# A change to a kernel

A Trainium2 kernel in raw Bass. Each change is traced through the code before it is run; then its result is given, and at the end why.

## The inputs

The reference program's inputs, by name, type and shape:

~~~text
L0_attn_inp: float32 [4, 2048, 512]
L0_attn_W_in: float32 [512, 2048]
L0_attn_conv_w: float32 [4, 1, 1024]
L0_attn_conv_b: float32 [1024]
L0_attn_W_x: float32 [1024, 32]
L0_attn_W_dt: float32 [1024, 1024]
L0_attn_b_dt: float32 [1024]
L0_attn_W_out: float32 [1024, 512]
L0_attn_A: float32 [1024, 16]
L0_attn_D: float32 [1024]
L0_ffn_W_r: float32 [512, 512]
L0_ffn_W_k: float32 [512, 512]
L0_ffn_W_v: float32 [512, 512]
L0_ffn_mu_r: float32 [512]
L0_ffn_mu_k: float32 [512]
~~~

## The kernel

This version passes the check below. Parts that the changes do not touch are left out, as marked.

~~~python
from contextlib import ExitStack
import concourse.bass as bass
from concourse import mybir
F32 = mybir.dt.float32
F32R = mybir.dt.float32r
ALU = mybir.AluOpType
ACT = mybir.ActivationFunctionType
P = 128
BATCH, SEQ, DM = 4, 2048, 512
DI, DS, KC = 1024, 16, 4
EPS = 1e-5
NB = DM // P
ND = DI // P
# ... lines 14 to 18 left out
T = 256
TJ = T // P
TH = T + PAD_L + PAD_R
MC = SEQ // T
SG = 4
SD = 2
NG = DS // SG
NU = NG * ND
# ... lines 27 to 31 left out
NA = 3
NP = 2
ROW = SEQ + PAD_L + PAD_R
def ffn_phase(nc, name, x_in, w_r, w_k, w_v, mu_r, mu_k, out, ahead, hT_pad=None):
# ... lines 36 to 38 left out
    with ExitStack() as ctx:
        def sb(n, shape, dt=F32):
            return ctx.enter_context(nc.sbuf_tensor(f"{name}_{n}", shape, dt))
        def sem(n):
            return ctx.enter_context(nc.semaphore(f"{name}_{n}"))
        ident = sb("ident", [P, P])
# ... lines 45 to 79 left out
        s_id = sem("ident_made")
# ... lines 81 to 127 left out
        def groups(nth, of=range(NB)):
# ... lines 129 to 191 left out
        def _(pool):
            nc.gpsimd.memset(ident[:, :], 0.0).then_inc(s_id, 1)
            nc.gpsimd.memset(half[:, :], -0.5).then_inc(s_id, 1)
            pool.wait_ge(s_id, 2)
            nc.gpsimd.affine_select(out=ident[:, :], in_=ident[:, :], compare_op=ALU.not_equal, fill=1.0,
                                    base=0, pattern=[[-1, P]], channel_multiplier=1).then_inc(s_id, 1)
# ... lines 198 to 230 left out
        def _(act):
            def copy_weights(nth, of=range(NB)):
                for g, n, o in groups(nth, of):
                    act.wait_ge(s_wt, g + 1)
                    nc.scalar.activation(w_hi[:, n, o, :], ps_t[o % 2][:, :], ACT.Copy).then_inc(s_wh, 1)
            def first_high_xk():
                for f in range(NB):
                    act.wait_ge(s_mk, f + 1)
                    nc.scalar.activation(xk_hi[:, f, :], mix[:, f, :], ACT.Copy).then_inc(s_hi0, 1)
            def copy_xhT(i, slot, seq_start):
                if not (isinstance(i, int) and i < 2):
                    act.wait_ge(s_xr, i - 1)
                if seq_start:
                    nc.scalar.activation(xhT[:, slot, :, 0], ident[:, 0:NB], ACT.Copy, scale=0.0).then_inc(s_prev, 1)
                else:
                    act.wait_ge(s_tc, NB * i)
                    nc.scalar.activation(xhT[:, slot, :, 0], xhT[:, 1 - slot, :, FT], ACT.Copy).then_inc(s_prev, 1)
                for f in range(NB):
                    act.wait_ge(s_t, NB * i + f + 1)
                    nc.scalar.activation(xhT[:, slot, f, 1:FT + 1], ps_t[f % 2][:, :], ACT.Copy).then_inc(s_tc, 1)
            def high_xk(i):
# ... lines 252 to 254 left out
                nc.scalar.activation(xk_hi[:, :, :], mix[:, :, :], ACT.Copy).then_inc(s_hi, 1)
            def high_xr(i):
# ... lines 257 to 259 left out
                nc.scalar.activation(xr_hi[:, :, :], mix[:, :, :], ACT.Copy).then_inc(s_hi, 1)
            def copy_k(i, tiles=range(NB)):
                for d in tiles:
# ... lines 263 to 267 left out
                    nc.scalar.activation(ka_hi[:, d, :], ka[:, d, :], ACT.Copy).then_inc(s_relu, 1)
            def copy_r(i, tiles):
                if not (isinstance(i, int) and i == 0):
                    act.wait_ge(s_x1, FJ * i)
                for j in tiles:
                    act.wait_ge(s_kr, 2 * NB * i + NB + j + 1)
                    nc.scalar.activation(rt[:, j, :], ps_kr[j % 2][:, :], ACT.Tanh, scale=0.5).then_inc(s_kre, 1)
            def second_norm(i, c):
                act.wait_ge(s_nb, i + 1)
                for j in range(FJ):
                    nc.scalar.activation(h2[:, j, :], x[c][:, j, :], ACT.Identity, bias=shift2[:, j:j + 1],
                                         scale=rstd[:, 1, j:j + 1]).then_inc(s_h2, 1)
            def add_second_norm(i, c):
                for j in range(FJ):
                    ins = nc.scalar.activation(x[c][:, j, :], x[c][:, j, :], ACT.Identity, bias=shift2[:, j:j + 1],
                                               scale=gain2[:, j:j + 1])
                ins.then_inc(s_xs, 1)
            def copy_h2T(i, blocks):
                for f in blocks:
                    act.wait_ge(s_t2, NB * i + f + 1)
                    nc.scalar.activation(h2T[:, f, 0:FT], ps_t[f % 2][:, :], ACT.Copy).then_inc(s_t2c, 1)
            def prologue():
                act.wait_ge(s_id, 3)
# ... lines 291 to 451 left out
        def _(pe):
            M = nc.tensor
            def turn_weights(nth, of=range(NB)):
                for g, n, c in groups(nth, of):
# ... lines 456 to 461 left out
                    for o in range(NB):
                        ins = M.transpose(ps_t[c % 2][:, o * P:(o + 1) * P],
                                          w_nat[n][:, o, c * P:(c + 1) * P], ident[:, :])
                    ins.then_inc(s_wt, 1)
            def turn(i, src, ready, done, copied_before, blocks=range(NB)):
                pe.wait_ge(ready, FJ * (i + 1))
                for f in blocks:
                    copied_before(f)
                    for j in range(FJ):
                        ins = M.transpose(ps_t[f % 2][:, j * P:(j + 1) * P], src[:, j, f * P:(f + 1) * P], ident[:, :])
# ... lines 472 to 497 left out
            def split_product(ps, terms):
                last = len(terms) - 1
                for n, (a_hi, a_lo, b_hi, b_lo) in enumerate(terms):
                    M.matmul(ps, a_hi, b_lo, start=(n == 0), stop=False)
                    M.matmul(ps, a_hi, b_hi, start=False, stop=False)
                    ins = M.matmul(ps, a_lo, b_hi, start=False, stop=(n == last))
# ... lines 504 to 531 left out
            def prologue():
                pe.wait_ge(s_id, 3)
# ... lines 534 to 542 left out
            def w_in_means(half):
                for c in range(2 * half, 2 * half + 2):
                    if half:
                        pe.wait_ge(s_cen, c - 1)
                    for f in range(NB):
                        ins = M.matmul(ps_kr[c % 2][:, :], mean_w[:, :], ahead.w_in[:, f, 512 * c:512 * (c + 1)],
# ... lines 549 to 573 left out
def mixer_phase(nc, hT_pad, xs_in, ahead, w_dt, w_out, w_k, mu_r, mu_k, bc_dram, out):
    xs_v = xs_in.rearrange("b (c j p) d -> (b c) p j d", c=MC, p=P)
    out_v = out.rearrange("b (c j p) d -> (b c) p j d", c=MC, p=P)
    LAST = BATCH * MC - 1
    with ExitStack() as ctx:
        def sb(n, shape):
            return ctx.enter_context(nc.sbuf_tensor(f"mx_{n}", shape, F32))
        def sem(n):
            return ctx.enter_context(nc.semaphore(f"mx_{n}"))
        ident = sb("ident", [P, P])
        w_in_sb, w_x_sb = ahead.w_in, ahead.w_x
        w_dt_sb = sb("w_dt", [P, ND, DI])
        w_out_sb = sb("w_out", [P, ND, DM])
        cw, cb, bdt, d_sb, a_sb = ahead.cw, ahead.cb, ahead.bdt, ahead.d, ahead.a
        hst = sb("hst", [P, ND, DS])
        hT = [ahead.hT0, sb("hT1", [P, NB, TH])]
        u = sb("u", [P, 2, ND, T])
        en = sb("en", [P, 2, T])
        dl = sb("dl", [P, NL, T])
        du = sb("du", [P, 2, T])
        gy = sb("gy", [P, 2, ND, T])
        bs = sb("bs", [P, NG, SG, T])
        cs = sb("cs", [P, NG, SG, T])
        bc = sb("bc", [2 * DS, T])
        dbu = sb("dbu", [P, NM, SG, T])
        hc = sb("hc", [P, NC, SD, T])
        hx = sb("hx", [P, NX2, SD, T])
        hp = sb("hp", [P, NH, SG - SD, T])
# ... lines 602 to 610 stand in the diff
        ps_m = [ctx.enter_context(nc.psum_tensor(f"mx_ps_m{n}", [P, 512], F32)) for n in range(NP)]
        s_id = sem("ident_made")
        s_wv = ahead.s_wv
        s_wdt = sem("w_dt_loaded")
        s_wo = sem("w_out_loaded")
        s_ht = [ahead.s_h0, sem("hT_loaded1")]
        s_pi = sem("input_in_psum")
        s_pz = sem("gate_in_psum")
        s_pb = sem("bc_in_psum")
        s_pd = sem("dt_in_psum")
        s_po = sem("out_steps_summed")
        s_c0 = sem("conv_tap0")
        s_cv = sem("conv_steps")
        s_cq = sem("conv_ready")
        s_u = sem("u_ready")
        s_bc = sem("bc_copied")
        s_bcd = sem("bc_stored")
        s_bl = [sem(f"b_loaded{n}") for n in range(NG)]
        s_cl = [sem(f"c_loaded{n}") for n in range(NG)]
        s_abs = sem("dt_abs")
        s_rl = sem("dt_relu")
        s_en = sem("dt_exp")
        s_sp = sem("dt_log")
        s_dl = sem("delta_ready")
# ... lines 635 to 643 stand in the diff
        s_kd = sem("psum_state_kept")
        s_st = sem("sbuf_state_kept")
        s_m2 = sem("psum_states_times_c")
        s_m2x = sem("second_psum_states_times_c")
        s_rcx = sem("second_psum_states_summed")
        s_kdx = sem("second_psum_state_kept")
        s_pr = sem("sbuf_states_times_c")
        s_rc = sem("psum_states_summed")
        s_r = sem("sbuf_states_summed")
        s_zc = sem("z_copied")
        s_zs = sem("z_silu")
        s_yt = sem("y_token_major_copied")
        s_yd = sem("skip_in_psum")
        s_yb = sem("y_turned_back")
        s_g = sem("gated")
        s_x = sem("xs_loaded")
        s_bz = sem("bc_cleared")
        s_ri = sem("residual_in_psum")
        s_o = sem("out_ready")
        s_out = ahead.s_x2
        block = ctx.enter_context(nc.Block())
        IN_AT = [NG * b - NU - 9 for b in range(ND)]
        GATE_AT = [NG * b - 11 for b in range(ND)]
        BC_AT, CLEAR = [-10], -1
        DU_AT = [NG * b - 2 for b in range(ND)]
        SB = ND // 2
        DT_AT = [NG * b - 8 for b in range(ND)]
        U_SILU_AT = [SB * NG * k - NU + 5 for k in range(ND // SB)]
        Z_SILU_AT = [SB * NG * k + 5 for k in range(ND // SB)]
        YT_AT = [NG * b + NG + 5 for b in range(ND)]
        BACK_AT = [NG * b + NG + 5 for b in range(ND)]
        YG_AT = [NG * b + NG + 6 for b in range(ND)]
        OUT_AT = [NU - 6, NU - 2, NU + 2, NU + 10, NU + 13, NU + 14, NU + 15, NU + 18]
        OUT_PARTS = len(OUT_AT) // TJ
        LAST_OUT_AT = [24, 26]
        RES_AT = [NU - 7, NU + 12]
        EVAC_AT = [NU + 12, NU + 20]
        TAPS, ZCOPY, COPY = 1, 1, 2
        RELU, EXP, LOG, ADD = 2, 2, 3, 5
        KEEP_LAG, SUMC_LAG, SUM_LAG = 1, 3, 4
        TIMES = list(range(0, NU - NG, 2)) + list(range(NU - NG, NU))
        TIMES_AT = [n + 4 if n < NU - NG else n + 3 for n in TIMES]
        EARLIEST = IN_AT[0]
        DA_BANK = [p % NA for p in range(2 * NU - 1)] + [1]
        ALL_IN_PSUM = ()
# ... lines 689 to 697 stand in the diff
        def extra(n):
            return sum(m < n for m in ALL_IN_PSUM)
        def step_to(n):
            k = 1
            while n - k in ALL_IN_PSUM:
                k += 1
            return k
        def last_in_sbuf(n):
            while n % NU in ALL_IN_PSUM:
                n -= 1
            return n
        def is0(i):
            return isinstance(i, int) and i == 0
        def due(units, n, i, lag=0):
            shifts = [s for s in (2, 1, 0, -1) if not isinstance(i, int) or 0 <= i + s <= LAST]
            return [(b, s) for s in shifts for b, at in enumerate(units) if at + lag == n - NU * s]
        def due_before(units, n, lag=0):
            return [(b, c) for c in (1, 0) for b, at in enumerate(units) if at + lag + NU * c == n]
        def due_after(units, n, lag=0):
            return [b for b, at in enumerate(units) if at + lag == NU + n]
        def y_sum(b):
            return ps_y[b % 2][:, 0:T]
        def on_pe(p):
            return p % 2 == 0 and p // 2 % NG == ON_PE
        def du_bank(c, b):
            return ps_c if isinstance(c, int) and c == LAST and b >= ND - 2 else ps_m[b % 2]
        def m_bank(b):
            return ps_m[b % 2]
        def in_bank(b):
            return ps_m[(b + 1) % 2]
        def over_chunks(eng, prologue, body, epilogue=None):
            if prologue:
                prologue()
            for c in range(MC):
                body(c, c % 2, c == 0)
            with eng.Fori(1, BATCH - 1) as b:
                for c in range(MC):
                    body(MC * b + c, c % 2, c == 0)
            for c in range(MC):
                body(MC * (BATCH - 1) + c, c % 2, c == 0)
            if epilogue:
                epilogue()
        @block.sync
        def _(sp):
            def load_hT(b, c, par):
                sp.dma_start(hT[par][:, :, :], hT_pad[:, :, bass.ds(ROW * b + T * c, TH)]).then_inc(s_ht[par], 16)
            def spread(g, dst, done, first):
                rows = bc_dram[first + SG * g:first + SG * (g + 1), :].rearrange("s t -> (s t)")
                sp.dma_start(dst[:, g].rearrange("p s t -> p (s t)"),
                             rows.unsqueeze(0).to_broadcast([P, SG * T])).then_inc(done[g], 16)
            def store_bc(i):
                sp.wait_ge(s_bc, 16 * (i + 1))
                sp.dma_start(bc_dram[:, :], bc[:, :]).then_inc(s_bcd, 16)
            def load_bT():
                for k in range(SD):
                    sp.dma_start(bT[:, k, :], bc_dram[S_PE + k, :].rearrange("(j p) -> p j", p=P),
                                 allow_slow_non_contiguous=True).then_inc(s_bt, 16)
            def store_out(i):
                sp.wait_ge(s_o, TJ * (i + 1))
                sp.dma_start(out_v[i], xo[:, :, :]).then_inc(s_out, 16)
            def chunk(i, par, b_next, c_next):
                sp.wait_ge(s_pz, ND * (i + 1))
                if not (isinstance(i, int) and i + 2 > LAST):
                    load_hT(b_next, c_next, par)
                if not is0(i):
                    store_out(i - 1)
                    sp.wait_ge(s_out, 16 * i)
                    sp.dma_start(xo[:, :, :], xs_v[i]).then_inc(s_x, 16)
                store_bc(i + 1)
                sp.wait_ge(s_bcd, 16 * (i + 2))
                load_bT()
                for g in range(NG):
                    sp.wait_ge(s_m1, NU * i + NU - NG + g + 1)
                    spread(g, bs, s_bl, 0)
                for g in range(NG):
                    sp.wait_ge(s_m2, NU * i + NU - NG + g + 1)
                    sp.wait_ge(s_pr, NU * i + NU - NG + g + 1)
                    spread(g, cs, s_cl, DS)
            load_hT(0, 1, 1)
            sp.dma_start(w_dt_sb[:, :, :], w_dt.rearrange("(f p) n -> p f n", p=P)).then_inc(s_wdt, 16)
            sp.dma_start(w_out_sb[:, :, :], w_out.rearrange("(f p) n -> p f n", p=P)).then_inc(s_wo, 16)
            sp.wait_ge(ahead.s_out, 16 * BATCH * FC)
            sp.wait_ge(ahead.s_ht, 2 * BATCH * 16 + 16 * BATCH * FC)
            sp.dma_start(xo[:, :, :], xs_v[0]).then_inc(s_x, 16)
            store_bc(0)
            sp.wait_ge(s_bcd, 16)
            load_bT()
            for g in range(NG):
                spread(g, bs, s_bl, 0)
                spread(g, cs, s_cl, DS)
                if g < 2:
                    sp.wait_ge(s_bl[g], 16)
            def last_pair(b):
                for par in range(2):
                    chunk(MC * b + MC - 2 + par, par, b + 1, par)
            for par in range(2):
                chunk(par, par, 0, 2 + par)
            with sp.Fori(1, MC // 2 - 1) as c2:
                for par in range(2):
                    chunk(2 * c2 + par, par, 0, 2 * c2 + 2 + par)
            last_pair(0)
            with sp.Fori(1, BATCH - 1) as b:
                with sp.Fori(0, MC // 2 - 1) as c2:
                    for par in range(2):
                        chunk(MC * b + 2 * c2 + par, par, b, 2 * c2 + 2 + par)
                last_pair(b)
            for c in range(MC - 1):
                chunk(MC * (BATCH - 1) + c, c % 2, BATCH - 1, c + 2)
            sp.wait_ge(s_pz, ND * (LAST + 1))
            sp.dma_start(ahead.tokens(0), out.rearrange("b (c j p) d -> (b c) p j d", c=FC, p=P)[0]).then_inc(ahead.s_x0, 16)
            sp.dma_start(ahead.tokens(1), w_k.rearrange("(o p) c -> p o c", p=P)).then_inc(ahead.s_wk, 16)
            for n, m in enumerate((mu_r, mu_k)):
                sp.dma_start(ahead.mu[:, n, :], m.rearrange("(o p) -> p o", p=P),
                             allow_slow_non_contiguous=True).then_inc(ahead.s_mu, 16)
            store_out(LAST - 1)
            sp.wait_ge(s_out, 16 * LAST)
            sp.dma_start(xo[:, :, :], xs_v[LAST]).then_inc(s_x, 16)
            store_out(LAST)
        @block.gpsimd
        def _(pool):
            G = nc.gpsimd
            G.memset(ident[:, :], 0.0).then_inc(s_id, 1)
            pool.wait_ge(s_id, 1)
            G.affine_select(out=ident[:, :], in_=ident[:, :], compare_op=ALU.not_equal, fill=1.0,
                            base=0, pattern=[[-1, P]], channel_multiplier=1).then_inc(s_id, 1)
# ... lines 823 to 826 left out
            def times_b(i, n, k):
                b, g = divmod(n, NG)
# ... lines 829 to 833 left out
                if not (is0(i) and n < NM):
                    pool.wait_ge(s_sc, 2 * NU * i + 2 * (n - NM + 2))
                skip = SD if on_pe(2 * n) else 0
# ... lines 837 to 842 left out
            def times_c_sbuf(c, n):
                b, g = divmod(n, NG)
# ... lines 845 to 850 left out
                G.tensor_tensor(h, h, cs[:, g:g + k, SD:SG, :], ALU.mult).then_inc(s_pr, k - 1 + step_to(n))
            def delta_u(c, cp, b):
                pool.wait_ge(s_dl, ND * c + b + 1)
                G.tensor_tensor(du[:, b % 2, :], dl[:, b % NL, :], u[:, cp, b, :], ALU.mult).then_inc(s_du, 1)
            def prologue():
                for n in range(EARLIEST, 0):
                    for b, c in due_before(DT_AT, n, ADD):
                        add_log(c, b)
                    for b, c in due_before(DU_AT, n):
                        delta_u(c, c, b)
            def body(i, par, first):
                for n in range(NU):
                    if is0(i) and n < 2:
# ... lines 864 to 866 left out
                    for bb, s in due(DU_AT, n, i):
                        delta_u(i + s, (par + s) % 2, bb)
                    for m, s in due(TIMES_AT, n, i):
                        times_c(i + s, TIMES[m])
                    for bb, s in due(DT_AT, n, i, ADD):
                        add_log(i + s, bb)
# ... lines 873 to 878 left out
        def _(act):
            A = nc.scalar
            def first_tap(c, cp, b):
# ... lines 882 to 884 left out
                A.activation(u[:, cp, b, :], in_bank(b)[:, 0:T], ACT.Identity, bias=cb[:, b:b + 1],
                             scale=cw[:, 0, b:b + 1]).then_inc(s_c0, 1)
            def silu_u(c, cp, k):
                q = u[:, cp, SB * k:SB * (k + 1), :]
                act.wait_ge(s_cq, ND * c + SB * (k + 1))
                A.activation(q, q, ACT.Silu).then_inc(s_u, SB)
            def copy_y(c, b):
                act.wait_ge(s_r, NU * c + NG * (b + 1))
                A.activation(yt[:, b % 2, :], y_sum(b), ACT.Copy).then_inc(s_yt, 1)
            def skip(c, cp, b):
                act.wait_ge(s_u, ND * (c + 1))
                act.wait_ge(s_yt, ND * c + (b + 1))
                A.activation(y_sum(b), u[:, cp, b, :], ACT.Copy, scale=d_sb[:, b:b + 1]).then_inc(s_yd, 1)
            def copy_z(c, cp, b):
                act.wait_ge(s_pz, ND * c + (b + 1))
                if b == 0 and not (isinstance(c, int) and c < 2):
                    act.wait_ge(s_po, TJ * (c - 1))
                A.activation(gy[:, cp, b, :], m_bank(b)[:, 0:T], ACT.Copy).then_inc(s_zc, 1)
            def silu_z(c, cp, k):
                q = gy[:, cp, SB * k:SB * (k + 1), :]
                act.wait_ge(s_zc, ND * c + SB * (k + 1))
                A.activation(q, q, ACT.Silu).then_inc(s_zs, SB)
            def residual(c, j):
                act.wait_ge(s_x, 16 * (c + 1))
                if j == 0:
                    act.wait_ge(s_bc, 16 * (c + 2))
                else:
                    act.wait_ge(s_o, TJ * c + j)
                A.activation(ps_c[:, :], xo[:, j, :], ACT.Copy).then_inc(s_ri, 1)
            def copy_out(c, j):
                act.wait_ge(s_po, TJ * c + (j + 1))
                A.activation(xo[:, j, :], ps_c[:, :], ACT.Copy).then_inc(s_o, 1)
            def clear_bc(c):
                if not (isinstance(c, int) and c < 2):
                    act.wait_ge(s_o, TJ * (c - 1))
                A.activation(ps_c[0:2 * DS, 0:T], w_x_sb[0:2 * DS, :, :].rearrange("p k n -> p (k n)"), ACT.Copy,
                             scale=0.0).then_inc(s_bz, 1)
            def copy_bc(c):
                act.wait_ge(s_pb, c + 1)
                if not is0(c):
                    act.wait_ge(s_bcd, 16 * c)
                A.activation(bc[:, :], ps_c[0:2 * DS, 0:T], ACT.Copy).then_inc(s_bc, 16)
            def relu(c, b):
                act.wait_ge(s_pd, ND * c + (b + 1))
                if not (is0(c) and b < 2):
                    act.wait_ge(s_dl, ND * c + (b - 1))
                A.activation(en[:, b % 2, :], m_bank(b)[:, 0:T], ACT.Abs, bias=bdt[:, b:b + 1]).then_inc(s_abs, 1)
                A.activation(dl[:, b % NL, :], m_bank(b)[:, 0:T], ACT.Relu, bias=bdt[:, b:b + 1]).then_inc(s_rl, 1)
            def exp_neg(c, b):
                act.wait_ge(s_abs, ND * c + (b + 1))
                A.activation(en[:, b % 2, :], en[:, b % 2, :], ACT.Exp, scale=-1.0).then_inc(s_en, 1)
# ... lines 936 to 954 stand in the diff
                dst = da_sb if on_pe(p) else ps_da[DA_BANK[p]]
                for k in range(SD):
                    s = SG * g + SD * half + k
                    ins = A.activation(dst[:, k, :], dl[:, b % NL, :], ACT.Exp, scale=a_sb[:, b, s:s + 1])
                ins.then_inc(s_da, 1)
            def keep(c, n):
                if in_psum(2 * n + 1):
                    return
                b, g = divmod(n, NG)
                act.wait_ge(s_sc, 2 * (NU * c + n + 1))
                A.activation(hst[:, b, SG * g + SD:SG * (g + 1)], hp[:, n % NH, :, T - 1], ACT.Copy).then_inc(s_st, step_to(n))
            def before(p):
                return max(q for q in range(p - 2 * NU, p) if DA_BANK[q % (2 * NU)] == DA_BANK[p])
            def bank_scanned(i, p):
                if not is0(i) or before(p) >= 0:
                    act.wait_ge(s_sc, 2 * NU * i + (before(p) + 1))
            def keep_psum(i, p):
                m = before(p)
                if is0(i) and m < 0:
                    return
                n = m // 2
                b, g = divmod(n % NU, NG)
                if m % 2 == 0:
                    act.wait_ge(s_m2, NU * i + (n + 1))
                    A.activation(hst[:, b, SG * g:SG * g + SD], ps_da[DA_BANK[p]][:, :, T - 1], ACT.Copy).then_inc(s_kd, 1)
                    act.wait_ge(s_kd, NU * i + (n + 1))
                else:
                    act.wait_ge(s_m2x, NE * i + extra(n) + 1)
                    A.activation(hst[:, b, SG * g + SD:SG * (g + 1)], ps_da[DA_BANK[p]][:, :, T - 1], ACT.Copy).then_inc(s_kdx, 1)
# ... lines 984 to 990 stand in the diff
                        copy_bc(c)
                    for b, c in due_before(IN_AT, n, TAPS):
                        if not (b == 0 and c == 1):
                            first_tap(c, c, b)
                    if n == DT_AT[0] + RELU:
                        A.preload_act_table_set("natural_log_exp_and_others")
                    for b, c in due_before(DT_AT, n, RELU):
                        relu(c, b)
                        if b == 0:
                            exp_neg(c, b)
                            log(c, b)
                            first_tap(1, 1, 0)
                    for b, c in due_before(GATE_AT, n, ZCOPY):
                        copy_z(c, c, b)
                    for b, c in due_before(BC_AT, n, CLEAR):
                        clear_bc(c)
                    for b, c in due_before(DT_AT, n, EXP):
                        if b > 0:
                            exp_neg(c, b)
                    for b, c in due_before(DT_AT, n, LOG):
                        if b > 0:
# ... lines 1012 to 1019 stand in the diff
                        silu_z(c, c, k)
                    if due_before(Z_SILU_AT, n):
                        A.preload_act_table_set("natural_log_exp_and_others")
            def body(i, par, first):
                for n in range(NU):
                    b, g = divmod(n, NG)
                    if g == 0:
                        act.wait_ge(s_dl, ND * i + b + 1)
                    for half in range(2):
                        p = 2 * n + half
                        if on_pe(p):
                            pass
                        elif in_psum(before(p)):
                            keep_psum(i, p)
                            decay(i, p)
                        else:
                            bank_scanned(i, p)
                            decay(i, p)
                        if half == 0:
                            for bb, s in due(DT_AT, n, i, RELU):
                                relu(i + s, bb)
                            for bb, s in due(IN_AT, n, i, TAPS):
                                first_tap(i + s, (par + s) % 2, bb)
# ... lines 1043 to 1050 stand in the diff
                        keep(i, n - KEEP_LAG)
                    elif not is0(i):
                        keep(i - 1, NU + n - KEEP_LAG)
                    for bb, s in due(GATE_AT, n, i, ZCOPY):
                        copy_z(i + s, (par + s) % 2, bb)
                    for bb, s in due(BC_AT, n, i, CLEAR):
                        clear_bc(i + s)
                    for bb, s in due(BC_AT, n, i, COPY):
                        copy_bc(i + s)
                    for j, s in due(EVAC_AT, n, i):
                        copy_out(i + s, j)
                    for j, s in due(RES_AT, n, i):
                        if not (isinstance(i, int) and i + s == LAST):
                            residual(i + s, j)
                    for bb, s in due(DT_AT, n, i, EXP):
# ... lines 1066 to 1073 stand in the diff
                            silu_z(i + s, (par + s) % 2, k)
                        for k, s in due(U_SILU_AT, n, i):
                            silu_u(i + s, (par + s) % 2, k)
                        A.preload_act_table_set("natural_log_exp_and_others")
            def epilogue():
                for n in range(NU):
                    if n < KEEP_LAG:
                        keep(LAST, NU + n - KEEP_LAG)
                    for b in due_after(YT_AT, n):
                        copy_y(LAST, b)
                        skip(LAST, LAST % 2, b)
            over_chunks(act, prologue, body, epilogue)
        @block.vector
        def _(dve):
            V = nc.vector
            def weights():
                dve.wait_ge(s_wv, 16 * 6)
            def conv(c, cp, b, step):
                q = u[:, cp, b, :]
                if step == 1:
                    dve.wait_ge(s_c0, ND * c + (b + 1))
                else:
                    dve.wait_ge(s_cv, (KC - 2) * ND * c + ((KC - 2) * b + step - 1))
                V.scalar_tensor_tensor(out=q, in0=in_bank(b)[:, step:step + T], scalar=cw[:, step, b:b + 1],
                                       in1=q, op0=ALU.mult, op1=ALU.add).then_inc(s_cq if step == KC - 1 else s_cv, 1)
            def gated(c, cp, b):
                q = gy[:, cp, b, :]
                dve.wait_ge(s_zs, ND * c + (b + 1))
                dve.wait_ge(s_yb, ND * c + (b + 1))
                V.tensor_tensor(q, y_sum(b), q, ALU.mult).then_inc(s_g, 1)
            def last_residual(j):
                dve.wait_ge(s_po, TJ * LAST + (j + 1))
                dve.wait_ge(s_x, 16 * (LAST + 1))
                V.tensor_tensor(xo[:, j, :], ps_m[j][:, :], xo[:, j, :], ALU.add).then_inc(s_o, 1)
            def scan(i, n, half, k, first):
                b, g = divmod(n, NG)
# ... lines 1110 to 1112 left out
                s = SD * half + k
                bank = ps_da[DA_BANK[p]][:, k, :]
                if on_pe(p):
                    if k == 0:
                        dve.wait_ge(s_db, ND * i + b + 1)
# ... lines 1118 to 1122 left out
                if k == SD - 1:
                    ins.then_inc(s_sc, 1)
            def times_c(i, n):
                b, g = divmod(n, NG)
# ... lines 1127 to 1129 left out
                if not (is0(i) and n < NC):
                    dve.wait_ge(s_rc, NU * i + (n - NC + 1))
                V.tensor_tensor(hc[:, n % NC, :, :], ps_da[DA_BANK[2 * n]][:, :, :], cs[:, g, 0:SD, :],
                                ALU.mult).then_inc(s_m2, 1)
            def times_c_second(i, n):
                g, e = n % NG, extra(n)
                dve.wait_ge(s_sc, 2 * NU * i + (2 * n + 2))
                if not (is0(i) and e < NX2):
                    dve.wait_ge(s_rcx, NE * i + (e - NX2 + 1))
                V.tensor_tensor(hx[:, e % NX2, :, :], ps_da[DA_BANK[2 * n + 1]][:, :, :], cs[:, g, SD:SG, :],
                                ALU.mult).then_inc(s_m2x, 1)
            def prologue():
                weights()
                for n in range(EARLIEST, 0):
                    for b, c in due_before(IN_AT, n, TAPS):
                        for step in range(1, KC):
                            conv(c, c, b, step)
            def finish(i, par, n):
                for b, s in due(YG_AT, n, i):
                    gated(i + s, (par + s) % 2, b)
            def taps(i, par, n, step):
                for b, s in due(IN_AT, n, i, TAPS):
                    conv(i + s, (par + s) % 2, b, step)
            def body(i, par, first):
                for n in range(NU):
# ... lines 1155 to 1163 left out
                    if not (is0(i) and n < NH):
# ... lines 1165 to 1170 left out
                    taps(i, par, n, 1)
                    times_c(i, n)
                    taps(i, par, n, 2)
                    scan(i, n, 1, 1, first)
                    finish(i, par, n)
                    taps(i, par, n, 3)
            def epilogue():
# ... lines 1178 to 1180 left out
                for j in range(TJ):
# ... lines 1182 to 1184 left out
        def _(pe):
            M = nc.tensor
            def input_product(c, cp, b):
                if is0(c):
# ... lines 1189 to 1192 left out
                if b == 0:
                    pe.wait_ge(s_ht[cp], 8 * (c - cp) + 16)
                for f in range(NB):
                    ins = M.matmul(in_bank(b)[:, 0:TH], w_in_sb[:, f, b * P:(b + 1) * P], hT[cp][:, f, :],
                                   start=(f == 0), stop=(f == NB - 1))
                ins.then_inc(s_pi, 1)
            def gate_product(c, cp, b):
# ... lines 1200 to 1203 left out
                for f in range(NB):
                    ins = M.matmul(m_bank(b)[:, 0:T], w_in_sb[:, f, DI + b * P:DI + (b + 1) * P], hT[cp][:, f, PAD_L:PAD_L + T],
                                   start=(f == 0), stop=(f == NB - 1))
                ins.then_inc(s_pz, 1)
            def bc_product(c, cp):
                pe.wait_ge(s_bz, c + 1)
                pe.wait_ge(s_u, ND * (c + 1))
                for k in range(ND):
                    ins = M.matmul(ps_c[0:2 * DS, 0:T], w_x_sb[:, k, :], u[:, cp, k, :],
                                   start=False, stop=(k == ND - 1), skip_group_check=True)
                ins.then_inc(s_pb, 1)
            def dt_product(c, cp, b):
                pe.wait_ge(s_zc, ND * c + (b + 1))
                pe.wait_ge(s_u, ND * (c + 1))
                if not (is0(c) and b < 2):
                    pe.wait_ge(s_duc, ND * c + (b - 1))
                for k in range(ND):
                    ins = M.matmul(m_bank(b)[:, 0:T], w_dt_sb[:, k, b * P:(b + 1) * P], u[:, cp, k, :],
                                   start=(k == 0), stop=(k == ND - 1))
                ins.then_inc(s_pd, 1)
            def out_product(c, cp, j, bs):
                if bs[0] == 0:
                    pe.wait_ge(s_ri, TJ * c + (j + 1))
                pe.wait_ge(s_g, ND * c + (bs[-1] + 1))
                for b in bs:
                    ins = M.matmul(ps_c[:, :], gy[:, cp, b, j * P:(j + 1) * P], w_out_sb[:, b, :],
                                   start=False, stop=(b == ND - 1), skip_group_check=True)
                if bs[-1] == ND - 1:
                    ins.then_inc(s_po, 1)
            def last_out_product(j, bs):
                if bs[0] == 0:
                    pe.wait_ge(s_rl, ND * (LAST + 1))
                pe.wait_ge(s_g, ND * LAST + (bs[-1] + 1))
                for b in bs:
                    ins = M.matmul(ps_m[j][:, :], gy[:, LAST % 2, b, j * P:(j + 1) * P], w_out_sb[:, b, :],
                                   start=(b == 0), stop=(b == ND - 1), skip_group_check=True)
                if bs[-1] == ND - 1:
                    ins.then_inc(s_po, 1)
            def turn_onto(b, pair, first):
                for k in range(SD):
                    for j in range(TJ):
                        ins = M.matmul(y_sum(b)[:, j * P:(j + 1) * P], pair[:, k, j * P:(j + 1) * P], ident[:, :],
                                       is_transpose=True, start=(first and k == 0 and j == 0), stop=False,
                                       skip_group_check=True)
                return ins
            def turn_du(c, b):
                if isinstance(c, int) and c == LAST and b >= ND - 2:
                    pe.wait_ge(s_o, TJ * LAST)
                    if b == ND - 1:
                        pe.wait_ge(s_duc, ND * LAST + b)
                else:
                    pe.wait_ge(s_zc, ND * c + (b + 3))
                pe.wait_ge(s_du, ND * c + (b + 1))
# ... lines 1257 to 1271 stand in the diff
                if g == 0 and not (is0(c) and b < 2):
                    pe.wait_ge(s_g, ND * c + (b - 1))
                pe.wait_ge(s_m2, NU * c + (n + 1))
                turn_onto(b, hc[:, n % NC], g == 0).then_inc(s_rc, 1)
            def sum_states(c, n):
                b = n // NG
                if n in ALL_IN_PSUM:
                    e = extra(n)
                    pe.wait_ge(s_m2x, NE * c + e + 1)
                    turn_onto(b, hx[:, e % NX2], False).then_inc(s_rcx, 1)
                else:
                    pe.wait_ge(s_pr, NU * c + (n + 1))
                    turn_onto(b, hp[:, n % NH], False).then_inc(s_r, step_to(n))
            def turn_back(c, b):
                pe.wait_ge(s_yd, ND * c + (b + 1))
                for j in range(TJ):
                    ins = M.matmul(y_sum(b)[:, j * P:(j + 1) * P], yt[:, b % 2, j * P:(j + 1) * P], ident[:, :],
                                   is_transpose=True, start=False, stop=(j == TJ - 1), skip_group_check=True)
                ins.then_inc(s_yb, 1)
            def prologue():
                pe.wait_ge(s_id, 2)
                for n in range(EARLIEST, 0):
                    for b, c in due_before(DU_TURN_AT, n):
                        turn_du(c, b)
                    for b, c in due_before(DT_AT, n):
                        pe.wait_ge(s_wdt, 16)
                        dt_product(c, c, b)
                    for b, c in due_before(GATE_AT, n):
                        gate_product(c, c, b)
                    for b, c in due_before(IN_AT, n):
                        if not (b == 0 and c == 1):
                            input_product(c, c, b)
                    if n == DT_AT[0]:
                        input_product(1, 1, 0)
                    for b, c in due_before(BC_AT, n):
                        pe.wait_ge(s_wv, 16 * 6)
                        bc_product(c, c)
                pe.wait_ge(s_wo, 16)
            def body(i, par, first):
                for n in range(NU):
                    if isinstance(i, int) and i == LAST and n in LAST_OUT_AT:
                        k = LAST_OUT_AT.index(n)
                        for j in range(TJ):
# ... lines 1315 to 1322 stand in the diff
                        j, k = divmod(part, OUT_PARTS)
                        out_product(i + s, (par + s) % 2, j, range(ND // OUT_PARTS * k, ND // OUT_PARTS * (k + 1)))
                    for b, s in due(BC_AT, n, i):
                        bc_product(i + s, (par + s) % 2)
                    for b, s in due(DT_AT, n, i):
                        dt_product(i + s, (par + s) % 2, b)
                    for b, s in due(GATE_AT, n, i):
                        gate_product(i + s, (par + s) % 2, b)
                    for b, s in due(IN_AT, n, i):
                        input_product(i + s, (par + s) % 2, b)
                    if n >= SUM_LAG:
                        sum_states(i, n - SUM_LAG)
                    elif not is0(i):
                        sum_states(i - 1, NU + n - SUM_LAG)
                    if n >= SUMC_LAG:
                        sum_psum_states(i, n - SUMC_LAG)
                    elif not is0(i):
                        sum_psum_states(i - 1, NU + n - SUMC_LAG)
                    for b, s in due(BACK_AT, n, i):
                        turn_back(i + s, b)
            def epilogue():
                for n in range(BACK_AT[-1] + 1 - NU):
                    if n < SUM_LAG:
                        sum_states(LAST, NU + n - SUM_LAG)
                    if n < SUMC_LAG:
                        sum_psum_states(LAST, NU + n - SUMC_LAG)
                    for b in due_after(BACK_AT, n):
                        turn_back(LAST, b)
                    if n == 2:
                        for j in range(TJ):
                            last_out_product(j, range(4, 6))
                    if n == 4:
                        for j in range(TJ):
                            last_out_product(j, range(6, 7))
                for j in range(TJ):
# ... lines 1358 to 1361 left out
        def sb(n, shape):
            return ctx.enter_context(nc.sbuf_tensor(f"mx_{n}", shape, F32))
        def sem(n):
            return ctx.enter_context(nc.semaphore(f"mx_{n}"))
# ... lines 1366 to 1395 left out
def program(nc, inp, w_in, conv_w, conv_b, w_x, w_dt, b_dt, w_out, a_mat, d_vec, w_r, w_k, w_v, mu_r, mu_k, out):
# ... lines 1397 to 1399 left out
    bc_dram = nc.dram_tensor("bc_scratch", (2 * DS, T), F32).ap()
    with ExitStack() as ctx:
        ahead = Ahead(nc, ctx, w_in, conv_w, conv_b, w_x, b_dt, d_vec, a_mat)
        ffn_phase(nc, "f1", inp, w_r, w_k, w_v, mu_r, mu_k, xs, ahead, hT_pad)
        mixer_phase(nc, hT_pad, xs, ahead, w_dt, w_out, w_k, mu_r, mu_k, bc_dram, x2)
# ... lines 1405 to 1422 left out
~~~

## The check

Each version is built for the chip and then run in the instruction-level simulator with its race detector on. The run must end, and the outputs must be finite and agree with the reference within bounds. A version can fail by a data race, a semaphore race, a deadlock, NaN or inf, wrong values, a read of memory that it has not written, or a refusal by the build. The simulator fills memory that was never written with NaN and refuses most reads of bytes that still belong to an earlier tile.

## Change 1, to the kernel above

~~~diff
--- before.py
+++ after.py
@@ -602,9 +602,8 @@
         xo = sb("xo", [P, TJ, DM])
         yt = sb("yt", [P, 2, T])
         da_sb = sb("da_sb", [P, SD, T])
-        duT = sb("duT", [P, TJ, P])
+        dbuT = sb("dbuT", [P, SD, TJ, P])
         bT = sb("bT", [P, SD, TJ])
-        bdiag = sb("bdiag", [P, TJ, SD, P])
         ps_y = [ctx.enter_context(nc.psum_tensor(f"mx_ps_y{n}", [P, 512], F32)) for n in range(2)]
         ps_c = ctx.enter_context(nc.psum_tensor("mx_ps_c", [P, 512], F32))
         ps_da = [ctx.enter_context(nc.psum_tensor(f"mx_ps_da{n}", [P, SD, T], F32)) for n in range(NA)]
@@ -635,9 +634,8 @@
         s_du = sem("du_ready")
         s_m1 = sem("dbu_ready")
         s_dut = sem("du_turned")
-        s_duc = sem("turned_du_copied")
+        s_duc = sem("turned_du_times_b")
         s_bt = sem("b_columns_loaded")
-        s_bd = sem("b_diagonals_ready")
         s_db = sem("dbu_in_psum")
         s_da = sem("da_ready")
         s_sc = sem("scanned")
@@ -689,9 +687,8 @@
         ON_PE = 2
         S_PE = SG * ON_PE
         DU_TURN_AT = [NG * b - 1 for b in range(ND)]
-        DU_COPY_AT = [NG * b for b in range(ND)]
-        DIAG_AT = [-1]
-        DBU_AT = [NG * b + ON_PE - 1 for b in range(ND)]
+        DU_TIMES_B_AT = [NG * b for b in range(ND)]
+        DBU_TURN_AT = [NG * b + ON_PE - 1 for b in range(ND)]
         NE = len(ALL_IN_PSUM)
         def in_psum(p):
             return p % 2 == 0 or p % (2 * NU) // 2 in ALL_IN_PSUM
@@ -936,19 +933,17 @@
             def log(c, b):
                 act.wait_ge(s_en, ND * c + (b + 1))
                 A.activation(en[:, b % 2, :], en[:, b % 2, :], ACT.Ln, bias=1.0).then_inc(s_sp, 1)
-            def copy_du(c, b):
+            def turned_du_times_b(c, b):
                 act.wait_ge(s_dut, ND * c + (b + 1))
                 if not (is0(c) and b == 0):
                     act.wait_ge(s_db, ND * c + b)
-                A.activation(duT[:, :, :].rearrange("p j d -> p (j d)"), du_bank(c, b)[:, 0:T], ACT.Copy).then_inc(s_duc, 1)
-            def b_diagonals(c):
-                act.wait_ge(s_bt, 16 * SD * (c + 1))
-                if not is0(c):
-                    act.wait_ge(s_db, ND * c)
-                for j in range(TJ):
-                    for k in range(SD):
-                        ins = A.activation(bdiag[:, j, k, :], ident[:, :], ACT.Copy, scale=bT[:, k, j:j + 1])
-                ins.then_inc(s_bd, 16)
+                if b == 0:
+                    act.wait_ge(s_bt, 16 * SD * (c + 1))
+                for k in range(SD):
+                    for j in range(TJ):
+                        ins = A.activation(dbuT[:, k, j, :], du_bank(c, b)[:, j * P:(j + 1) * P], ACT.Copy,
+                                           scale=bT[:, k, j:j + 1])
+                ins.then_inc(s_duc, 1)
             def decay(i, p):
                 n, half = divmod(p, 2)
                 b, g = divmod(n, NG)
@@ -984,7 +979,6 @@
                     act.wait_ge(s_kdx, NE * i + extra(n) + 1)
             def prologue():
                 act.wait_ge(s_wv, 16 * 6)
-                act.wait_ge(s_id, 2)
                 A.preload_act_table_set("silu_and_others")
                 for n in range(EARLIEST, 0):
                     for b, c in due_before(BC_AT, n + 1, COPY):
@@ -1012,8 +1006,6 @@
                             log(c, b)
                     if due_before(Z_SILU_AT, n):
                         A.preload_act_table_set("silu_and_others")
-                    for b, c in due_before(DIAG_AT, n):
-                        b_diagonals(c)
                     for k, c in due_before(U_SILU_AT, n):
                         silu_u(c, c, k)
                     for k, c in due_before(Z_SILU_AT, n):
@@ -1043,8 +1035,8 @@
                             for bb, s in due(YT_AT, n, i):
                                 copy_y(i + s, bb)
                                 skip(i + s, (par + s) % 2, bb)
-                            for bb, s in due(DU_COPY_AT, n, i):
-                                copy_du(i + s, bb)
+                            for bb, s in due(DU_TIMES_B_AT, n, i):
+                                turned_du_times_b(i + s, bb)
                     if on_pe(2 * n + 2):
                         decay(i, 2 * n + 2)
                     if n >= KEEP_LAG:
@@ -1066,8 +1058,6 @@
                         exp_neg(i + s, bb)
                     for bb, s in due(DT_AT, n, i, LOG):
                         log(i + s, bb)
-                    for bb, s in due(DIAG_AT, n, i):
-                        b_diagonals(i + s)
                     if due(Z_SILU_AT, n, i):
                         A.preload_act_table_set("silu_and_others")
                         for k, s in due(Z_SILU_AT, n, i):
@@ -1257,15 +1247,13 @@
                 for j in range(TJ):
                     ins = M.transpose(du_bank(c, b)[:, j * P:(j + 1) * P], du[:, b % 2, j * P:(j + 1) * P], ident[:, :])
                 ins.then_inc(s_dut, 1)
-            def b_times_du(c, b):
+            def turn_dbu(c, b):
                 n = NG * b + ON_PE
-                if b == 0:
-                    pe.wait_ge(s_bd, 16 * (c + 1))
                 pe.wait_ge(s_duc, ND * c + (b + 1))
                 pe.wait_ge(s_sc, 2 * NU * c + (2 * n - 2))
-                for j in range(TJ):
-                    ins = M.matmul(ps_da[DA_BANK[2 * n]][:, :, j * P:(j + 1) * P], duT[:, j, :], bdiag[:, j, :, :],
-                                   start=(j == 0), stop=(j == TJ - 1), skip_group_check=True)
+                for k in range(SD):
+                    for j in range(TJ):
+                        ins = M.transpose(ps_da[DA_BANK[2 * n]][:, k, j * P:(j + 1) * P], dbuT[:, k, j, :], ident[:, :])
                 ins.then_inc(s_db, 1)
             def sum_psum_states(c, n):
                 b, g = divmod(n, NG)
@@ -1315,8 +1303,8 @@
                             last_out_product(j, range(2 * k, 2 * k + 2))
                     for b, s in due(DU_TURN_AT, n, i):
                         turn_du(i + s, b)
-                    for b, s in due(DBU_AT, n, i):
-                        b_times_du(i + s, b)
+                    for b, s in due(DBU_TURN_AT, n, i):
+                        turn_dbu(i + s, b)
                     for part, s in due(OUT_AT, n, i):
                         if isinstance(i, int) and i + s == LAST:
                             continue
~~~

### Trace

1. The hunks, in order.
 - Buffers: `duT` [P,2,128] and `bdiag` [P,2,2,128] go; `dbuT` [P,2,2,128] comes. `bT` [P,2,2] stays.
 - Semaphores: `s_bd` goes; `s_duc` keeps its object under a new label.
 - Schedules: `DIAG_AT` goes; `DU_COPY_AT` becomes `DU_TIMES_B_AT` and `DBU_AT` becomes `DBU_TURN_AT`, with the same numbers.
 - ScalarE functions: `copy_du` and `b_diagonals` merge into `turned_du_times_b`, which reads `du_bank` and `bT` and writes `dbuT`.
 - ScalarE prologue: `act.wait_ge(s_id, 2)` and the `b_diagonals(c)` call go.
 - ScalarE body: the call at `DU_COPY_AT` is renamed, and the `DIAG_AT` call goes.
 - TensorE: `b_times_du` (two matmuls) becomes `turn_dbu` (four transposes into `ps_da`), and the `s_bd` wait goes.
 - TensorE body: the call is renamed.

2. Space and names. `duT` was 1024 bytes per partition and `bdiag` 2048; `dbuT` is 2·2·128·4 = 2048, so SBUF shrinks by 1 KiB. Every visible use of the old names is replaced. ScalarE's `s_id` wait guarded its read of `ident` in `b_diagonals`, which is gone; the printed ScalarE code of this phase reads `ident` nowhere else. That removal is harmless on the visible lines.

3. Is the arithmetic the same? `turn_du` puts du in PSUM with time on partitions: partition t, columns j·128+d. The ACTIVATE scales by `bT[:, k, j:j + 1]`, one value per time partition, giving `dbuT[t,k,j,d]` = B[k, 128j+t]·du. The transpose of `dbuT[:, k, j, :]` lands in `ps_da[...][:, k, j*P:(j + 1) * P]` with d on partitions. The old product against a diagonal gave the same tensor, so the layout agrees.

4. Is the new TensorE write legal? `ps_da` is [P,2,256] fp32, exactly one 2 KiB bank, and each transpose fills 128 contiguous columns. If each transpose clears the bank's written-bits, the data of the others stays: the Trainium skill's PSUM page says only bits are cleared, and that four 128×128 transposes packed into one bank are sound because nothing accumulates. All are fp32, so the two-byte slot rule does not apply.

5. Is the `ps_da` bank free when `turn_dbu` writes? For b=0, n=2 and p=4, `DA_BANK[4]` = 1, whose previous user is p=1. The wait `s_sc >= 2 * NU * c + (2 * n - 2)` is 2 in chunk 0, so scans p=0 and p=1 have finished. For b=3, p=28 and the previous user is 25; the wait is 26, which covers it. For b=7, n=30, p=60: the previous user is 57 and the wait is 58. The previous users are odd, and with `ALL_IN_PSUM = ()` their states are not kept in PSUM, so no `keep_psum` read is pending.

6. Can `dbuT` be overwritten while TensorE reads it? It is a single buffer. `act.wait_ge(s_db, ND * c + b)` makes b=1 of chunk 0 wait for 1, the increment on the last transpose of b=0. For b=0 of chunk 1 the wait is 8, which is b=7 of chunk 0. TensorE reads only after `s_duc >= ND * c + (b + 1)`, raised on the fourth ACTIVATE; ScalarE's queue is strict FIFO. Both directions hold.

7. Is `du_bank` released early? `s_duc` is now raised after four reads of the bank rather than one, on the last of them. `dt_product` waits `s_duc >= ND * c + (b - 1)` before rewriting the bank of block b-2, and `turn_du` for the last block waits likewise. The waits inside `input_product` and `gate_product` are left out.

8. Now `bT`, whose reader has moved. Its writer is `load_bT`, two DMAs of 16 each on `s_bt`. The read-after-write side: at b=0 the wait is 16·2·(c+1), so 32 for chunk 0 and 64 for chunk 1. Blocks 1 to 7 follow on the same queue. A full count means both loads landed, so fresh data is guaranteed at b=0.

9. Does anything keep the next `load_bT` behind the last read? Formerly `b_diagonals(c)` was the only reader, at `DIAG_AT = [-1]`, before chunk c began. Now the reads are at `DU_TIMES_B_AT` = 0, 4, 8, …, 24, 28 of chunk c.

10. The SP side for chunk i: `chunk` waits `s_pz`, loads `hT`, does `store_out(i - 1)` (`s_o >= 2i`) for i>0, waits `s_out`, loads `xo`, then runs `store_bc(i + 1)`, which waits `s_bc >= 16 * (i + 2)`. It then waits `s_bcd >= 16 * (i + 2)` and calls `load_bT()`. The gate that matters is `copy_bc(i+1)`, scheduled at `BC_AT` + `COPY` = -10+2 = -8, so n = 32-8 = 24 of chunk i.

11. ScalarE order at n=24: `turned_du_times_b(i, 6)` is inside `half == 0`, before the `copy_bc` call later in the same n. So b=6 precedes it in the FIFO and is ordered before the load. At n=28, `turned_du_times_b(i, 7)` comes after `copy_bc(i+1)`.

12. Could another SP wait reach n=28? `s_o >= 2i` comes from `copy_out(i-1)` at n=12 and n=20 of chunk i. `s_pz` for chunk i belongs to gates issued at n ≤ 17. The `s_m1` waits come after `load_bT`. No wait on `s_duc` or `s_db` appears in SP code. Nothing therefore orders the load after the b=7 read.

13. Concretely, in chunk 0: `copy_bc(1)` at n=24 makes `s_bc` 32; SP stores, sees `s_bcd` 32, and rewrites `bT` with chunk 1's columns. The four ACTIVATEs for (0,7) read `bT` after that point in the queue, with only `s_dut >= 8` and `s_db >= 7` before them; `s_bt` is waited on only at b=0. The write and the reads touch the same bytes with no edge either way. The two DMA latencies roughly compete with four steps of decays, so block 7 may well take the next chunk's B, giving wrong values too.

14. Is `s_bt` itself unsound? The next increments follow `copy_bc(c+1)`, which follows the b=0 wait in ScalarE's queue, so no foreign increment can meet that wait.

15. Deadlock: the `s_bt` wait at n=0 of chunk c needs loads gated by `copy_bc(c)` at n=24 of chunk c-1, earlier on ScalarE. No cycle forms on the printed lines.

16. Weighing: arithmetic, PSUM and `dbuT` hold; the lifetime of `bT` does not. The unordered pair exists in every chunk but the last, first in chunk 0, and the race detector should report it before outputs are compared. Wrong values are the secondary possibility. The forecast is a data race on `bT`.

Verdict before the run: it fails with a data race (chance of passing: 4 in 100).

### Result

The version failed with a data race.

~~~text
RaceCondition: Single-core race (core 0)
READ(mx_bT) without proper synchronization with prior op WRITE(mx_bT) that updates mx_b_columns_loaded to 48, but this READ only waited on mx_b_columns_loaded >= 32. The prior op is SDMA packets on HWDGE queue of SP (qSPDynamicHW) engines 0,1,2,3,4,5,6,7,8,9,10,11,12,13,14,15 (#87 on engine 0).
Prior Instruction I-6153 :  SP DMACopy wait:S[mx_bc_stored]>=32 out=[dt.float32@mx_bT_set:[[4, 128], [1, 2], [1, 1]]] in=[dt.float32@bc_scratch_set+2048:[[1, 128], [128, 2], [1, 1]]] queue=qSPDynamicHW mode=Copy oob_is_err=True cce_op=AluOpType.bypass single_packet=False ant_dge_precooked=True  update:S[mx_b_columns_loaded]+=16
Current Instruction I-10966 : ACT Activation wait:S[mx_dbu_in_psum]>=7 out=[dt.float32@mx_dbuT_set:[[512, 128], [1, 128]]] in=[dt.float32@mx_ps_m1_set:[[512, 128], [1, 128]], 0, dt.float32@mx_bT_set:[[4, 128], [1, 1]], 0] func=ActivationFunctionType.Copy 
~~~

## Trying a fix

Step 13 names this fault: block 7 of chunk 0, waiting `mx_dbu_in_psum` >= 7, reads `mx_bT`; the prior SP write raises `mx_b_columns_loaded` to 48, past its 32. A repair can hold `load_bT` until `s_duc` counts that chunk's eight blocks.

~~~diff
--- before.py
+++ after.py
@@ -763,4 +763,5 @@
                 store_bc(i + 1)
                 sp.wait_ge(s_bcd, 16 * (i + 2))
+                sp.wait_ge(s_duc, ND * (i + 1))
                 load_bT()
                 for g in range(NG):
~~~

The count `ND * (i + 1)` is reached by the last ACTIVATE of block 7, so every read of `bT` in chunk i precedes both loads. The risk is a cycle: that ACTIVATE needs `turn_du`, `delta_u` and earlier scans, whose printed SP inputs are issued before this wait. The `bs` spreads behind it already await `s_m1` for n=28. No buffer or semaphore is added. A left-out wait, or a fault in the new transposes that the race hid, remains possible; passing is likely. Chance of passing: 91 in 100.

The patched version passed the check.

The pass confirms that the race on `bT` is gone and that the wait adds no deadlock; the patched version was not run on a chip. It cures the fault: both loads follow block 7's ACTIVATEs, and the whole change stays. It gives up loading the next chunk's columns between n=24 and n=28, and the spreads queued behind wait too. The new wait could equally stand before the `s_bcd` wait.

## Why change 1 failed

A single buffer may be refilled only after an edge from its last read. This rule is read from the code. In the passing kernel `b_diagonals(c)` read `bT` at n=-1 of its chunk, ahead of `copy_bc(c + 1)` on the same queue, so the store's wait gave that edge without naming `bT`.

A chip is exposed too (not run): the Trainium skill's overview calls unsynchronised concurrent access to the same memory a real hazard, and block 7 could take chunk 1's B.

The trace in hindsight. The forecast before the run was right, by the right cause. Steps 9 to 13 decided it and hold.

Step 13's "DMA latencies roughly compete with four steps of decays" was a guess about timing, and no run shows which values block 7 gets without the added wait. Step 7 left `input_product` and `gate_product` to left-out waits.

The patched version adds only the wait for `bT`'s last read, and it passed. It keeps the transposes and `dbuT`, so steps 3 to 6 stand there too, and the check found no second fault behind the race.

To carry over. When a change moves a buffer's last read later, find what releases the buffer's next write and check that it still comes after that read; here the release, `copy_bc(c + 1)`, once followed every read of chunk c's columns and now falls between blocks 6 and 7.
